# A change to a kernel

A Trainium2 kernel in Tile for eight cores. Each change is traced through the code before it is run; then its result is given, and at the end why.

## The inputs

From the reference program:

~~~python
kernel_name = 'mk_hybrid_d1_jaxref_r8_17b80a'
~~~

The reference program's inputs, by name, type and shape, before any split over the cores:

~~~text
L0_attn_a_x: bfloat16 [8, 256, 128]
L0_attn_a_norm_w: bfloat16 [128]
L0_attn_a_norm_b: bfloat16 [128]
L0_attn_a_W_in: bfloat16 [512, 128]
L0_attn_a_conv_w: bfloat16 [256, 4]
L0_attn_a_conv_b: bfloat16 [256]
L0_attn_a_W_dt: bfloat16 [256, 256]
L0_attn_a_b_dt: bfloat16 [256]
L0_attn_a_W_B: bfloat16 [16, 256]
L0_attn_a_W_C: bfloat16 [16, 256]
L0_attn_a_D: bfloat16 [256]
L0_attn_a_A_log: bfloat16 [256, 16]
L0_attn_a_W_out: bfloat16 [128, 256]
L0_attn_b_W_attn: bfloat16 [128, 384]
L0_attn_b_b_attn: bfloat16 [384]
L0_attn_b_W_proj: bfloat16 [128, 128]
L0_attn_b_b_proj: bfloat16 [128]
L0_ffn_Wr1: bfloat16 [128, 32]
L0_ffn_br1: bfloat16 [32]
L0_ffn_Wr2: bfloat16 [32, 8]
L0_ffn_br2: bfloat16 [8]
L0_ffn_Ws1: bfloat16 [128, 512]
L0_ffn_bs1: bfloat16 [512]
L0_ffn_Ws2: bfloat16 [512, 128]
L0_ffn_bs2: bfloat16 [128]
L0_ffn_We1: bfloat16 [8, 128, 512]
L0_ffn_be1: bfloat16 [8, 512]
L0_ffn_We2: bfloat16 [8, 512, 128]
L0_ffn_be2: bfloat16 [8, 128]
~~~

## The kernel

This version passes the check below.

~~~python
from concourse import bass, mybir
F32 = mybir.dt.float32
BF = mybir.dt.bfloat16
U32 = mybir.dt.uint32
AF = mybir.ActivationFunctionType
ALU = mybir.AluOpType
AX = mybir.AxisListType
EPS = 1e-5
NEG = -1.0e30
P = 128
NB = 2
def input_shard_spec():
    return {"L0_attn_a_x": (("core_a", "core_b", "hbm"), None, None)}
def kernel(tc, ins, outs):
    nc = tc.nc
    I = {k[3:]: v for k, v in ins.items()}
    out = outs[0]
    ctx = [
        tc.sbuf_pool(name="const", bufs=1),
        tc.sbuf_pool(name="work", bufs=2),
        tc.tile_pool(name="pss", bufs=8, space=bass.MemoryType.PSUM),
        tc.manual_schedule(engines={mybir.EngineType.Activation}),
    ]
    cp, wp, ps, _ = [c.__enter__() for c in ctx]
    def ct(shape, dt=BF, name=None):
        return cp.tile(shape, dt, name=name)
    def wt(shape, dt=BF, name=None, bufs=None):
        kw = {} if bufs is None else {"bufs": bufs}
        return wp.tile(shape, dt, name=name, tag=name, **kw)
    def sm(name):
        return ps.tile([P, 512], F32, name=name, tag="sm")
    mm = nc.tensor.matmul
    g = nc.gpsimd
    V = nc.vector
    S = nc.scalar
    flat = lambda ap: ap.rearrange("p a b -> p (a b)")
    def table(name):
        S.preload_act_table_set(name)
    EXPLN = "natural_log_exp_and_others"
    SILU = "silu_and_others"
    x_sb = ct([P, NB, P], name="x_sb")
    nc.sync.dma_start(out=x_sb[:], in_=I["attn_a_x"][0].rearrange("(b p) c -> p b c", p=P))
    w_in = ct([P, 4, P], name="w_in")
    nc.sync.dma_start(out=w_in[:], in_=I["attn_a_W_in"][:, :].rearrange("(m p) d -> p m d", p=P))
    w_dt = ct([P, 2, 256], name="w_dt")
    nc.sync.dma_start(out=w_dt[:], in_=I["attn_a_W_dt"][:, :].rearrange("(m p) d -> p m d", p=P))
    conv_w = ct([P, 2, 4], name="conv_w")
    S.dma_start(out=conv_w[:], in_=I["attn_a_conv_w"][:, :].rearrange("(m p) k -> p m k", p=P))
    a_log = ct([P, 2, 16], name="a_log")
    S.dma_start(out=a_log[:], in_=I["attn_a_A_log"][:, :].rearrange("(m p) n -> p m n", p=P))
    table(EXPLN)
    ones = ct([P, P], name="ones")
    V.memset(ones[:], 1.0)
    ident = ct([P, P], name="ident")
    g.affine_select(out=ident[:], in_=ones[:], compare_op=ALU.is_equal, fill=0.0, base=0,
                    pattern=[[-1, P]], channel_multiplier=1)
    def col2(key, name, eng):
        t = ct([P, 2], name=name)
        eng.dma_start(out=t[:], in_=I[key][:].rearrange("(m p) -> p m", p=P))
        return t
    nw = ct([P, 2], name="nw")
    g.dma_start(out=nw[:, 0:1], in_=I["attn_a_norm_w"][:].rearrange("(p o) -> p o", o=1))
    g.dma_start(out=nw[:, 1:2], in_=I["attn_a_norm_b"][:].rearrange("(p o) -> p o", o=1))
    conv_b = col2("attn_a_conv_b", "conv_b", g)
    b_dt = col2("attn_a_b_dt", "b_dt", g)
    Dv = col2("attn_a_D", "Dv", g)
    w_bc = ct([32, 256], name="w_bc")
    nc.sync.dma_start(out=w_bc[0:16, :], in_=I["attn_a_W_B"][:, :])
    nc.sync.dma_start(out=w_bc[16:32, :], in_=I["attn_a_W_C"][:, :])
    w_out = ct([P, 256], name="w_out")
    nc.sync.dma_start(out=w_out[:], in_=I["attn_a_W_out"][:, :])
    NW = 9 * 512 + 384 + 32
    wraw = ct([P, NW], name="wraw")
    wp0 = ct([P, NW], name="wp0")
    OA, OR = 9 * 512, 9 * 512 + 384
    nc.sync.dma_start(out=wraw[:, OR:OR + 32], in_=I["ffn_Wr1"][:, :])
    nc.sync.dma_start(out=wraw[:, 4096:4608], in_=I["ffn_Ws1"][:, :])
    for h in range(2):
        nc.sync.dma_start(out=wraw[:, h * 2048:h * 2048 + 2048].rearrange("c (e i) -> c e i", e=4),
                          in_=I["ffn_We1"][4 * h:4 * h + 4].rearrange("e c i -> c e i"))
    wr2 = ct([33, 8], name="wr2")
    nc.sync.dma_start(out=wr2[0:32, :], in_=I["ffn_Wr2"][:, :])
    nc.sync.dma_start(out=wr2[32:33, :], in_=I["ffn_br2"][:].rearrange("(o e) -> o e", o=1))
    w2 = ct([P, 9, 4, P], name="w2")
    nc.sync.dma_start(out=w2[:, 8], in_=I["ffn_Ws2"][:, :].rearrange("(m p) c -> p m c", p=P))
    for h in range(2):
        for e in range(4 * h, 4 * h + 4):
            nc.sync.dma_start(out=w2[:, e], in_=I["ffn_We2"][e].rearrange("(m p) c -> p m c", p=P))
    nc.sync.dma_start(out=wraw[:, OA:OA + 384], in_=I["attn_b_W_attn"][:, :])
    bias2 = ct([P, P], name="bias2")
    V.memset(bias2[:], 0.0)
    nc.sync.dma_start(out=bias2[0:8, :], in_=I["ffn_be2"][:, :])
    nc.sync.dma_start(out=bias2[8:9, :], in_=I["ffn_bs2"][:].rearrange("(o c) -> o c", o=1))
    w_pr = ct([P, P], name="w_pr")
    nc.sync.dma_start(out=w_pr[:], in_=I["attn_b_W_proj"][:, :])
    b_pr = ct([1, P], name="b_pr")
    nc.sync.dma_start(out=b_pr[:], in_=I["attn_b_b_proj"][:].rearrange("(o c) -> o c", o=1))
    ea = ct([P, 2, 16], name="ea")
    S.activation(out=ea[:], in_=a_log[:], func=AF.Exp)
    nega = ct([P, 2, 16], name="nega")
    g.tensor_scalar(out=nega[:], in0=ea[:], scalar1=-1.0, scalar2=0.0, op0=ALU.mult, op1=ALU.add)
    cwd = ct([P, 2, 4, P], name="cwd")
    wx = ct([P, 2, 4, P], name="wx")
    wz = ct([P, 2, P], name="wz")
    wo = ct([P, 2, P], name="wo")
    wdt = ct([P, 2, 256], name="wdt")
    wbc = ct([P, 2, 32], name="wbc")
    diagA = ct([P, 2, 16, P], name="diagA")
    diagD = ct([P, 2, P], name="diagD")
    def prep1():
        for i in range(2):
            V.tensor_tensor(out=cwd[:, i], in0=ident[:].unsqueeze(1).to_broadcast([P, 4, P]),
                            in1=conv_w[:, i].unsqueeze(2).to_broadcast([P, 4, P]), op=ALU.mult)
        for i in range(2):
            t = sm("pw")
            mm(t[:], lhsT=w_in[:, i, :], rhs=flat(cwd[:, i]), start=True, stop=True)
            V.tensor_copy(out=flat(wx[:, i]), in_=t[:])
        t = sm("pw")
        for i in range(2):
            mm(t[:, i * P:(i + 1) * P], lhsT=w_in[:, 2 + i, :], rhs=ident[:], start=True, stop=True)
        for kt in range(2):
            mm(t[:, 256 + kt * 32:288 + kt * 32], lhsT=w_bc[:, kt * P:kt * P + P], rhs=ident[0:32, 0:32], start=True, stop=True)
        V.tensor_copy(out=flat(wz[:]), in_=t[:, 0:256])
        V.tensor_copy(out=flat(wbc[:]), in_=t[:, 256:320])
        t = sm("pw")
        for kt in range(2):
            for mt in range(2):
                mm(t[:, kt * 256 + mt * P: kt * 256 + mt * P + P], lhsT=w_dt[:, mt, kt * P:kt * P + P], rhs=ident[:], start=True, stop=True)
        V.tensor_copy(out=flat(wdt[:]), in_=t[:])
    def prep_diagA(i, eng):
        for q in range(4):
            eng.tensor_tensor(out=diagA[:, i, 4 * q:4 * q + 4], in0=ident[:].unsqueeze(1).to_broadcast([P, 4, P]),
                              in1=nega[:, i, 4 * q:4 * q + 4].unsqueeze(2).to_broadcast([P, 4, P]), op=ALU.mult)
    def prep2():
        g.tensor_tensor(out=diagD[:], in0=ident[:].unsqueeze(1).to_broadcast([P, 2, P]),
                        in1=Dv[:].unsqueeze(2).to_broadcast([P, 2, P]), op=ALU.mult)
        t = sm("pw")
        for i in range(2):
            mm(t[:, i * P:(i + 1) * P], lhsT=w_out[:, i * P:(i + 1) * P], rhs=ident[:], start=True, stop=True)
        S.copy(out=flat(wo[:]), in_=t[:, 0:256])
    zeros = ct([P, P], name="zeros")
    maskq = ct([P, P], name="maskq")
    maskk = ct([P, P], name="maskk")
    sel4 = ct([P, 4, P], name="sel4")
    i4 = ct([P, 4], F32, name="i4")
    iota8 = ct([P, 8], F32, name="iota8")
    tmat = ct([P, P], name="tmat")
    def consts2():
        g.memset(zeros[:], 0.0)
        g.affine_select(out=maskq[:], in_=zeros[:], compare_op=ALU.is_ge, fill=NEG, base=0,
                        pattern=[[-1, P]], channel_multiplier=1)
        g.affine_select(out=maskk[:], in_=zeros[:], compare_op=ALU.is_ge, fill=NEG, base=0,
                        pattern=[[1, P]], channel_multiplier=-1)
        V.tensor_reduce(out=i4[:], in_=ident[:].rearrange("p (j r) -> p r j", j=4)[:, 0:4, :], op=ALU.add, axis=AX.X)
        g.tensor_copy(out=sel4[:], in_=i4[:].unsqueeze(2).to_broadcast([P, 4, P]))
        g.iota(iota8[:], pattern=[[1, 8]], base=0, channel_multiplier=0, allow_small_or_imprecise_dtypes=True)
        g.tensor_copy(out=tmat[:], in_=ident[:])
        g.memset(tmat[0:1, :], -1.0)
        g.memset(tmat[0:1, 0:1], 0.0)
        g.memset(q_pad[:], 0.0)
        g.memset(k_pad[:], 0.0)
        g.memset(mneg[:], 0.0)
        g.memset(wb[:], 0.0)
    def wprep(k):
        o = k * 512
        w = min(512, NW - o)
        t = sm("pwp")
        mm(t[:, 0:w], lhsT=tmat[:], rhs=wraw[:, o:o + w], start=True, stop=True)
        S.copy(out=wp0[:, o:o + w], in_=t[:, 0:w])
        if k < 8:
            src = I["ffn_be1"][k:k + 1, :]
        elif k == 8:
            src = I["ffn_bs1"][:].rearrange("(o i) -> o i", o=1)
        if k < 9:
            nc.sync.dma_start(out=wp0[0:1, o:o + w], in_=src)
        else:
            nc.sync.dma_start(out=wp0[0:1, OA:OA + 384], in_=I["attn_b_b_attn"][:].rearrange("(o c) -> o c", o=1))
            nc.sync.dma_start(out=wp0[0:1, OR:OR + 32], in_=I["ffn_br1"][:].rearrange("(o c) -> o c", o=1))
    xnT = ct([P, 3 + NB * P], name="xnT")
    V.memset(xnT[:, 0:3], 0.0)
    hlast = ct([P, 32], F32, name="hlast")
    q_pad = ct([P, 16, 32], name="q_pad")
    k_pad = ct([P, 16, 32], name="k_pad")
    mneg = ct([P, 4, 32], name="mneg")
    wb = ct([P, P], name="wb")
    v_aug = ct([P, NB, 16, 9], name="v_aug")
    V.memset(v_aug[:], 1.0)
    kT = ct([P, NB, 4, P], name="kT")
    onesr = ones[0:1, :]
    wall = ct([P, NB, 9], F32, name="wall")
    V.memset(wall[:], 1.0)
    hr = ct([33, NB, P], name="hr")
    V.memset(hr[32:33], 1.0)
    epsc = ct([P, 1], F32, name="epsc")
    V.memset(epsc[:], EPS)
    xns = [ct([P, P], name=f"xn{q}") for q in range(3)]
    for t in xns:
        V.memset(t[:, 0:1], 1.0)
    xn_next = [0]
    def stats(xin):
        st = wt([P, 6], F32, "st")
        V.bn_stats(out=st[:], in_=xin)
        mv = wt([P, 2], F32, "mv")
        V.bn_aggr(out=mv[:], in_=st[:])
        return mv
    def rsqrt(v):
        l = wt([P, 1], F32, "rsl", bufs=4)
        S.activation(out=l[:], in_=v, func=AF.Ln, bias=epsc[:])
        r = wt([P, 1], F32, "rsr", bufs=4)
        S.activation(out=r[:], in_=l[:], func=AF.Exp, scale=-0.5)
        return r
    def ln_T(xin):
        mv = stats(xin)
        r = rsqrt(mv[:, 1:2])
        xn = xns[xn_next[0] % 3]
        xn_next[0] += 1
        V.tensor_scalar(out=xn[:, 1:P], in0=xin[:, 1:P], scalar1=mv[:, 0:1], scalar2=r[:], op0=ALU.subtract, op1=ALU.mult)
        t = sm("pt")
        mm(t[:, 0:P], lhsT=xn[:], rhs=ident[:], start=True, stop=True)
        xT = wt([P, P], BF, "xT")
        S.copy(out=xT[:], in_=t[:, 0:P])
        return xT
    M = [dict() for _ in range(NB)]
    def mamba_ln(b):
        m = M[b]
        t0 = b * P
        xb = x_sb[:, b, :]
        mv = stats(xb)
        r1 = rsqrt(mv[:, 1:2])
        v1 = wt([P, 1], F32, "v1")
        V.tensor_scalar(out=v1[:], in0=mv[:, 1:2], scalar1=r1[:], scalar2=r1[:], op0=ALU.mult, op1=ALU.mult)
        r2 = rsqrt(v1[:])
        xc0 = wt([P, P], F32, "xc0")
        V.tensor_scalar(out=xc0[:], in0=xb, scalar1=mv[:, 0:1], scalar2=r1[:], op0=ALU.subtract, op1=ALU.mult)
        xn = wt([P, P], BF, "xn")
        V.tensor_scalar(out=xn[:], in0=xc0[:], scalar1=r2[:], scalar2=None, op0=ALU.mult)
        m["res"] = wt([P, P], F32, "res")
        g.tensor_tensor(out=m["res"][:], in0=xc0[:], in1=xb, op=ALU.add)
        t = sm("pt")
        mm(t[:, 0:P], lhsT=xn[:], rhs=ident[:], start=True, stop=True)
        V.tensor_scalar(out=xnT[:, 3 + t0:3 + t0 + P], in0=t[:, 0:P], scalar1=nw[:, 0:1], scalar2=nw[:, 1:2], op0=ALU.mult, op1=ALU.add)
    def mamba_in(b):
        m = M[b]
        t0 = b * P
        px = sm("px")
        for i in range(2):
            for k in range(4):
                mm(px[:, i * P:i * P + P], lhsT=wx[:, i, k, :], rhs=xnT[:, t0 + k:t0 + k + P], start=(k == 0), stop=(k == 3))
        for i in range(2):
            mm(px[:, 256 + i * P:256 + i * P + P], lhsT=wz[:, i, :], rhs=xnT[:, 3 + t0:3 + t0 + P], start=True, stop=True)
        xc = m["xc"] = wt([P, 2, P], BF, "xc")
        for i in range(2):
            S.activation(out=xc[:, i, :], in_=px[:, i * P:i * P + P], func=AF.Silu, bias=conv_b[:, i:i + 1])
        zs = m["zs"] = wt([P, 2, P], BF, "zs")
        S.activation(out=flat(zs[:]), in_=px[:, 256:512], func=AF.Silu)
    def mamba_dt(b):
        m = M[b]
        xc = m["xc"]
        pd = sm("pd")
        for mt in range(2):
            for kt in range(2):
                mm(pd[:, mt * P:mt * P + P], lhsT=wdt[:, kt, mt * P:mt * P + P], rhs=xc[:, kt, :], start=(kt == 0), stop=(kt == 1))
        pbt = sm("pbt")
        for kt in range(2):
            mm(pbt[:, 0:32], lhsT=xc[:, kt, :], rhs=wbc[:, kt, :], start=(kt == 0), stop=(kt == 1))
        uc = wt([P, 2, P], F32, "uc")
        for i in range(2):
            V.tensor_scalar(out=uc[:, i, :], in0=pd[:, i * P:i * P + P], scalar1=b_dt[:, i:i + 1], scalar2=40.0, op0=ALU.add, op1=ALU.min)
        bct = wt([P, 32], F32, "bct")
        V.tensor_copy(out=bct[:], in_=pbt[:, 0:32])
        eu = wt([P, 2, P], F32, "eu")
        S.activation(out=eu[:], in_=uc[:], func=AF.Exp)
        lu = wt([P, 2, P], F32, "lu")
        S.activation(out=lu[:], in_=eu[:], func=AF.Ln, bias=1.0)
        dt = m["dt"] = wt([P, 2, P], BF, "dt")
        for i in range(2):
            V.scalar_tensor_tensor(out=dt[:, i, :], in0=pd[:, i * P:i * P + P], scalar=b_dt[:, i:i + 1], in1=lu[:, i, :], op0=ALU.add, op1=ALU.max)
        dtx = wt([P, 2, P], BF, "dtx")
        V.tensor_tensor(out=dtx[:], in0=dt[:], in1=xc[:], op=ALU.mult)
        if b > 0:
            ad0 = wt([P, 2, 16], F32, "ad0")
            V.tensor_tensor(out=ad0[:], in0=nega[:], in1=dt[:, :, 0:1].to_broadcast([P, 2, 16]), op=ALU.mult)
            m["a0"] = wt([P, 2, 16], F32, "a0")
            S.activation(out=m["a0"][:], in_=ad0[:], func=AF.Exp)
        V.memset(dt[:, :, 0:1], 1.0e30)
        t = sm("pdt")
        for i in range(2):
            mm(t[:, i * P:i * P + P], lhsT=dtx[:, i, :], rhs=ident[:], start=True, stop=True)
        dxt = m["dxt"] = wt([P, 2, P], BF, "dxt")
        V.tensor_copy(out=flat(dxt[:]), in_=t[:, 0:256])
        m["dB"] = wt([P, 16, P], BF, "dB")
        m["dC"] = wt([P, 16, P], BF, "dC")
        for q in range(4):
            (V if b == 0 else g).tensor_tensor(out=m["dB"][:, 4 * q:4 * q + 4], in0=ident[:].unsqueeze(1).to_broadcast([P, 4, P]),
                            in1=bct[:, 4 * q:4 * q + 4].unsqueeze(2).to_broadcast([P, 4, P]), op=ALU.mult)
            g.tensor_tensor(out=m["dC"][:, 4 * q:4 * q + 4], in0=ident[:].unsqueeze(1).to_broadcast([P, 4, P]),
                            in1=bct[:, 16 + 4 * q:20 + 4 * q].unsqueeze(2).to_broadcast([P, 4, P]), op=ALU.mult)
        m["Cb"] = wt([P, 16, P], BF, "Cb")
        m["at"] = {}
    def mamba_exp(b, q, i):
        m = M[b]
        pa = sm("pa")
        for k in range(4):
            mm(pa[:, k * P:k * P + P], lhsT=diagA[:, i, 4 * q + k, :], rhs=m["dt"][:, i, :], start=True, stop=True)
        at = m["at"][(q, i)] = wt([P, 512], F32, "at", bufs=16)
        S.activation(out=at[:], in_=pa[:], func=AF.Exp)
    def mamba_cb(b, q):
        m = M[b]
        t = sm("pcb")
        mm(t[:], lhsT=ones[:], rhs=flat(m["dC"][:, 4 * q:4 * q + 4]), start=True, stop=True)
        S.copy(out=flat(m["Cb"][:, 4 * q:4 * q + 4]), in_=t[:])
    def mamba_scan(b, q, i):
        m = M[b]
        if "py" not in m:
            m["py"] = sm("py")
            if b > 0:
                m["a0h"] = wt([P, 2, 16], BF, "a0h")
        py = m["py"]
        pbx = sm("pbx")
        mm(pbx[:], lhsT=m["dxt"][:, i, :], rhs=flat(m["dB"][:, 4 * q:4 * q + 4]), start=True, stop=(b == 0))
        if b > 0:
            s = slice(4 * q, 4 * q + 4)
            g.tensor_tensor(out=m["a0h"][:, i, s], in0=m["a0"][:, i, s], in1=hlast[:].rearrange("p (i n) -> p i n", i=2)[:, i, s], op=ALU.mult)
            mm(pbx[:].rearrange("p (n t) -> p n t", n=4)[:, :, 0], lhsT=ident[:], rhs=m["a0h"][:, i, s], start=False, stop=True)
        h = wt([P, 4, P], BF, "h", bufs=4)
        V.tensor_tensor_scan(out=flat(h[:]), data0=m["at"][(q, i)][:], data1=pbx[:], initial=0.0, op0=ALU.mult, op1=ALU.add)
        if b + 1 < NB:
            g.tensor_copy(out=hlast[:, i * 16 + 4 * q:i * 16 + 4 * q + 4].unsqueeze(2), in_=h[:, :, P - 1:P])
        hc = wt([P, 4, P], BF, "hc", bufs=4)
        V.tensor_tensor(out=hc[:], in0=h[:], in1=m["Cb"][:, 4 * q:4 * q + 4], op=ALU.mult)
        m.setdefault("hc", {})[(q, i)] = hc
        if q == 3 and False:
            pass
    def mamba_y(b, q, i):
        m = M[b]
        py, hc = m["py"], m["hc"][(q, i)]
        for k in range(4):
            mm(py[:, i * P:i * P + P], lhsT=ident[:], rhs=hc[:, k, :], start=(q == 0 and k == 0), stop=False)
        if q == 3:
            mm(py[:, i * P:i * P + P], lhsT=diagD[:, i, :], rhs=m["xc"][:, i, :], start=False, stop=True)
    def mamba_out(b):
        m = M[b]
        yg = wt([P, 2, P], BF, "yg")
        V.tensor_tensor(out=flat(yg[:]), in0=m["py"][:, 0:256], in1=flat(m["zs"][:]), op=ALU.mult)
        po = sm("po")
        for i in range(2):
            mm(po[:, 0:P], lhsT=yg[:, i, :], rhs=wo[:, i, :], start=(i == 0), stop=(i == 1))
        x1 = wt([P, P], F32, "x1")
        V.tensor_tensor(out=x1[:], in0=po[:, 0:P], in1=m["res"][:], op=ALU.add)
        return x1
    def ffn_pre(b, xin):
        xT = ln_T(xin[:])
        t = sm("prt")
        mm(t[0:32, 0:P], lhsT=wp0[:, OR:OR + 32], rhs=xT[:], start=True, stop=True)
        V.tensor_scalar(out=hr[0:32, b, :], in0=t[0:32, 0:P], scalar1=0.0, scalar2=None, op0=ALU.max)
        mm(t[:, 256:264], lhsT=hr[:, b, :], rhs=wr2[:], start=True, stop=True)
        lg = wt([P, 8], F32, "lg")
        V.tensor_copy(out=lg[:], in_=t[:, 256:264])
        mx = wt([P, 8], F32, "mx")
        ix = wt([P, 8], U32, "ix")
        V.max_with_indices(out_max=mx[:], out_indices=ix[:], in_=lg[:])
        ixf = wt([P, 2], F32, "ixf")
        V.tensor_copy(out=ixf[:], in_=ix[:, 0:2])
        mn = wt([P, 1], F32, "mn")
        V.tensor_scalar(out=mn[:], in0=mx[:, 0:1], scalar1=-1.0, scalar2=None, op0=ALU.mult)
        ee = wt([P, 8], F32, "ee")
        ss = wt([P, 1], F32, "ss")
        S.activation(out=ee[:], in_=mx[:], func=AF.Exp, bias=mn[:], accum_out=ss[:])
        rs = wt([P, 1], F32, "rs")
        V.reciprocal(out=rs[:], in_=ss[:])
        dg = wt([P, 1], F32, "dg")
        V.scalar_tensor_tensor(out=dg[:], in0=ee[:, 1:2], scalar=1.0, in1=rs[:], op0=ALU.subtract, op1=ALU.mult)
        eg = wt([P, 1], F32, "eg")
        S.activation(out=eg[:], in_=dg[:], func=AF.Exp, scale=0.5)
        w12 = wt([P, 2], F32, "w12")
        e1 = wt([P, 1], F32, "e1")
        V.tensor_scalar(out=e1[:], in0=eg[:], scalar1=1.0, scalar2=None, op0=ALU.add)
        V.reciprocal(out=w12[:, 0:1], in_=e1[:])
        V.tensor_tensor(out=w12[:, 1:2], in0=w12[:, 0:1], in1=eg[:], op=ALU.mult)
        wv = wall[:, b, :]
        ta = wt([P, 8], F32, "ta")
        V.tensor_scalar(out=ta[:], in0=iota8[:], scalar1=ixf[:, 0:1], scalar2=w12[:, 0:1], op0=ALU.is_equal, op1=ALU.mult)
        tb = wt([P, 8], F32, "tb")
        V.tensor_scalar(out=tb[:], in0=iota8[:], scalar1=ixf[:, 1:2], scalar2=w12[:, 1:2], op0=ALU.is_equal, op1=ALU.mult)
        V.tensor_tensor(out=wv[:, 0:8], in0=ta[:], in1=tb[:], op=ALU.add)
        V.tensor_copy(out=wb[:, 0:9], in_=wv)
        t2 = sm("pwt")
        mm(t2[:, 0:P], lhsT=wb[:], rhs=ident[:], start=True, stop=True)
        wT = wt([P, P], BF, "wT")
        V.tensor_copy(out=wT[:], in_=t2[:, 0:P])
        return xT, wT, wv
    def ffn_main(b, xin, pre, name):
        xT, wT, wv = pre
        xo = xin
        order = list(range(8)) + [8]
        for k, e in enumerate(order):
            ph = sm("ph")
            for c in range(4):
                mm(ph[:, c * P:c * P + P], lhsT=wp0[:, e * 512 + c * P:e * 512 + c * P + P], rhs=xT[:], start=True, stop=True)
            hT = wt([P, 4, P], BF, "hT", bufs=4)
            S.activation(out=flat(hT[:]), in_=ph[:], func=AF.Silu)
            po = sm("pe")
            for c in range(4):
                mm(po[:, 0:P], lhsT=hT[:, c, :], rhs=w2[:, e, c, :], start=(c == 0), stop=(c == 3 and e != 8))
            if k == 8:
                xn = wt([P, P], F32, name)
            else:
                xn = wt([P, P], F32, "xa", bufs=4)
            if e == 8:
                mm(po[:, 0:P], lhsT=wT[:], rhs=bias2[:], start=False, stop=True)
                V.tensor_tensor(out=xn[:], in0=po[:, 0:P], in1=xo[:], op=ALU.add)
            else:
                V.scalar_tensor_tensor(out=xn[:], in0=po[:, 0:P], scalar=wv[:, e:e + 1], in1=xo[:], op0=ALU.mult, op1=ALU.add)
            xo = xn
        return xo
    def attn(b, xin):
        xT = ln_T(xin[:])
        pq = sm("pq")
        mm(pq[:, 0:384], lhsT=xT[:], rhs=wp0[:, OA:OA + 384], start=True, stop=True)
        S.mul(out=q_pad[:, :, 0:8], in_=pq[:, 0:128].rearrange("p (h d) -> p h d", h=16), mul=8.0 ** -0.5)
        V.tensor_copy(out=k_pad[:, :, 0:8], in_=pq[:, 128:256].rearrange("p (h d) -> p h d", h=16))
        S.copy(out=v_aug[:, b, :, 0:8], in_=pq[:, 256:384].rearrange("p (h d) -> p h d", h=16))
        qT = wt([P, 4, P], BF, "qT")
        for src, dst, cpy in ((q_pad, qT[:], V.tensor_copy), (k_pad, kT[:, b], S.copy)):
            t = sm("ptq")
            for gq in range(4):
                mm(t[:, gq * P:gq * P + P], lhsT=flat(src[:, gq * 4:gq * 4 + 4, :]), rhs=ident[:], start=True, stop=True)
            cpy(out=flat(dst), in_=t[:])
        mxs = []
        for kb in range(b + 1):
            m = wt([P, 4, 4], F32, f"m{kb}")
            for j in range(4):
                t = sm("psq")
                if kb == b:
                    mm(t[:].rearrange("p (a k) -> p a k", a=4), lhsT=ident[:], rhs=maskq[:].unsqueeze(1).to_broadcast([P, 4, P]), start=True, stop=False)
                for gq in range(4):
                    o = gq * P
                    mm(t[:, o:o + P], lhsT=qT[32 * j:32 * j + 32, gq, :], rhs=kT[32 * j:32 * j + 32, kb, gq, :], start=(kb != b), stop=(kb != b or gq == 3))
                V.tensor_reduce(out=m[:, j, :], in_=t[:].rearrange("p (g k) -> p g k", g=4), op=ALU.max, axis=AX.X)
            mxs.append(m)
        if b > 0:
            mt = wt([P, 4, 4], F32, "mt")
            V.tensor_tensor(out=mt[:], in0=mxs[0][:], in1=mxs[1][:], op=ALU.max)
        else:
            mt = mxs[0]
        V.tensor_scalar(out=mneg[:, :, 0:4], in0=mt[:], scalar1=-1.0, scalar2=None, op0=ALU.mult)
        t = sm("ptm")
        mm(t[:, 0:P], lhsT=flat(mneg[:]), rhs=ident[:], start=True, stop=True)
        mT = wt([P, P], BF, "mT")
        V.tensor_copy(out=mT[:], in_=t[:, 0:P])
        pts = []
        for kb in range(b + 1):
            pT = wt([P, 4, 4, P], BF, f"pT{kb}")
            for j in range(4):
                t = sm("pst")
                if kb == b:
                    mm(t[:].rearrange("p (a k) -> p a k", a=4), lhsT=ident[:], rhs=maskk[:].unsqueeze(1).to_broadcast([P, 4, P]), start=True, stop=False)
                for gq in range(4):
                    o = gq * P
                    mm(t[:, o:o + P], lhsT=kT[32 * j:32 * j + 32, kb, gq, :], rhs=qT[32 * j:32 * j + 32, gq, :], start=(kb != b), stop=False)
                    mm(t[:, o:o + P], lhsT=sel4[32 * j:32 * j + 32, gq, :], rhs=mT[32 * j:32 * j + 32, :], start=False, stop=(kb != b or gq == 3))
                S.activation(out=flat(pT[:, j]), in_=t[:], func=AF.Exp)
            pts.append(pT)
        pav = sm("pav")
        for j in range(4):
            for gq in range(4):
                hh = gq * 4 + j
                for kb in range(b + 1):
                    mm(pav[:, hh * 9:hh * 9 + 9], lhsT=pts[kb][:, j, gq, :], rhs=v_aug[:, kb, hh, :], start=(kb == 0), stop=(kb == b))
        pv = pav[:, 0:144].rearrange("p (h d) -> p h d", d=9)
        rc = wt([P, 16, 1], F32, "rc")
        V.reciprocal(out=rc[:], in_=pv[:, :, 8:9])
        ya = wt([P, 16, 8], BF, "ya")
        V.tensor_tensor(out=ya[:], in0=pv[:, :, 0:8], in1=rc[:].to_broadcast([P, 16, 8]), op=ALU.mult)
        t = sm("pty")
        mm(t[:, 0:P], lhsT=flat(ya[:]), rhs=ident[:], start=True, stop=True)
        yT = wt([P, P], BF, "yT")
        V.tensor_copy(out=yT[:], in_=t[:, 0:P])
        pp = sm("ppr")
        mm(pp[:, 0:P], lhsT=yT[:], rhs=w_pr[:], start=True, stop=False)
        mm(pp[:, 0:P], lhsT=onesr, rhs=b_pr[:], start=False, stop=True)
        x3 = wt([P, P], F32, "x3")
        V.tensor_tensor(out=x3[:], in0=pp[:, 0:P], in1=xin[:], op=ALU.add)
        return x3
    mine = ct([P, NB, P], name="mine")
    every = ct([P, 8, NB, P], name="every")
    mamba_ln(0)
    prep1()
    mamba_ln(1)
    prep_diagA(0, V)
    table(SILU)
    mamba_in(0)
    mamba_in(1)
    table(EXPLN)
    mamba_dt(0)
    prep_diagA(1, g)
    consts2()
    prep2()
    ex = lambda b, i, q: mamba_exp(b, q, i)
    for i in range(2):
        for q in range(4):
            mamba_exp(0, q, i)
            if i == 0:
                mamba_cb(0, q)
    mamba_dt(1)
    for i in range(2):
        for q in range(4):
            mamba_scan(0, q, i)
            mamba_y(0, q, i)
    for i in range(2):
        for q in range(4):
            mamba_exp(1, q, i)
            if i == 0:
                mamba_cb(1, q)
    for k in [9, 8, 0, 1, 2, 3, 4, 5, 6, 7]:
        wprep(k)
    x1 = mamba_out(0)
    pre = ffn_pre(0, x1)
    table(SILU)
    x2 = ffn_main(0, x1, pre, "x2")
    table(EXPLN)
    x3 = attn(0, x2)
    pre0 = ffn_pre(0, x3)
    for i in range(2):
        for q in range(4):
            mamba_scan(1, q, i)
            mamba_y(1, q, i)
    table(SILU)
    x40 = ffn_main(0, x3, pre0, "x4")
    V.tensor_copy(out=mine[:, 0, :], in_=x40[:])
    table(EXPLN)
    x1 = mamba_out(1)
    pre1 = ffn_pre(1, x1)
    table(SILU)
    x2 = ffn_main(1, x1, pre1, "x2")
    table(EXPLN)
    x3 = attn(1, x2)
    pre1 = ffn_pre(1, x3)
    table(SILU)
    x41 = ffn_main(1, x3, pre1, "x4")
    V.tensor_copy(out=mine[:, 1, :], in_=x41[:])
    ev = every[:].rearrange("p r b c -> p r (b c)")
    mi = mine[:].rearrange("p b c -> p (b c)")
    with tc.collective(replica_groups=[list(range(8))], shared_outs=[ev], sems=1) as cc:
        (recv,) = cc.sems
        cc.remote_dma_broadcast_einops(ev, mi, remote_sem=recv, repeat="R p f -> S p R f")
        cc.wait_inc(recv, 16, acquire=[ev])
    for b in range(NB):
        nc.sync.dma_start(out=out[:, b * P:b * P + P, :].rearrange("r p c -> p r c"), in_=every[:, :, b, :])
    for c in reversed(ctx):
        c.__exit__(None, None, None)
~~~

## The check

Each version is built for the chip and then run in the instruction-level simulator with its race detector on. The run must end, and the outputs must be finite and agree with the reference within bounds. A version can fail by a data race, a semaphore race, a deadlock, NaN or inf, wrong values, a read of memory that it has not written, or a refusal by the build. The simulator fills memory that was never written with NaN and refuses most reads of bytes that still belong to an earlier tile. Tile gives a tile its slot at its first write; tiles of one tag take their slots in the order in which the code first writes them, while other ready work may be reordered; a deadlock over slots is found when the kernel is built.

## Change 1, to the kernel above

~~~diff
--- before.py
+++ after.py
@@ -18,7 +18,7 @@
     ctx = [
         tc.sbuf_pool(name="const", bufs=1),
         tc.sbuf_pool(name="work", bufs=2),
-        tc.tile_pool(name="pss", bufs=8, space=bass.MemoryType.PSUM),
+        tc.tile_pool(name="pss", bufs=1, space=bass.MemoryType.PSUM),
         tc.manual_schedule(engines={mybir.EngineType.Activation}),
     ]
     cp, wp, ps, _ = [c.__enter__() for c in ctx]
@@ -28,7 +28,9 @@
         kw = {} if bufs is None else {"bufs": bufs}
         return wp.tile(shape, dt, name=name, tag=name, **kw)
     def sm(name):
-        return ps.tile([P, 512], F32, name=name, tag="sm")
+        return ps.tile([P, 512], F32, name=name, tag="sm", bufs=4)
+    def mb(name):
+        return ps.tile([P, 512], F32, name=name, tag="mb", bufs=3)
     mm = nc.tensor.matmul
     g = nc.gpsimd
     V = nc.vector
@@ -182,7 +184,7 @@
     q_pad = ct([P, 16, 32], name="q_pad")
     k_pad = ct([P, 16, 32], name="k_pad")
     mneg = ct([P, 4, 32], name="mneg")
-    wb = ct([P, P], name="wb")
+    wb = ct([P, NB, P], name="wb")
     v_aug = ct([P, NB, 16, 9], name="v_aug")
     V.memset(v_aug[:], 1.0)
     kT = ct([P, NB, 4, P], name="kT")
@@ -209,17 +211,6 @@
         r = wt([P, 1], F32, "rsr", bufs=4)
         S.activation(out=r[:], in_=l[:], func=AF.Exp, scale=-0.5)
         return r
-    def ln_T(xin):
-        mv = stats(xin)
-        r = rsqrt(mv[:, 1:2])
-        xn = xns[xn_next[0] % 3]
-        xn_next[0] += 1
-        V.tensor_scalar(out=xn[:, 1:P], in0=xin[:, 1:P], scalar1=mv[:, 0:1], scalar2=r[:], op0=ALU.subtract, op1=ALU.mult)
-        t = sm("pt")
-        mm(t[:, 0:P], lhsT=xn[:], rhs=ident[:], start=True, stop=True)
-        xT = wt([P, P], BF, "xT")
-        S.copy(out=xT[:], in_=t[:, 0:P])
-        return xT
     M = [dict() for _ in range(NB)]
     def mamba_ln(b):
         m = M[b]
@@ -242,7 +233,7 @@
     def mamba_in(b):
         m = M[b]
         t0 = b * P
-        px = sm("px")
+        px = mb("px")
         for i in range(2):
             for k in range(4):
                 mm(px[:, i * P:i * P + P], lhsT=wx[:, i, k, :], rhs=xnT[:, t0 + k:t0 + k + P], start=(k == 0), stop=(k == 3))
@@ -299,38 +290,37 @@
         m["at"] = {}
     def mamba_exp(b, q, i):
         m = M[b]
-        pa = sm("pa")
+        pa = mb("pa")
         for k in range(4):
             mm(pa[:, k * P:k * P + P], lhsT=diagA[:, i, 4 * q + k, :], rhs=m["dt"][:, i, :], start=True, stop=True)
         at = m["at"][(q, i)] = wt([P, 512], F32, "at", bufs=16)
         S.activation(out=at[:], in_=pa[:], func=AF.Exp)
     def mamba_cb(b, q):
         m = M[b]
-        t = sm("pcb")
+        t = mb("pcb")
         mm(t[:], lhsT=ones[:], rhs=flat(m["dC"][:, 4 * q:4 * q + 4]), start=True, stop=True)
         S.copy(out=flat(m["Cb"][:, 4 * q:4 * q + 4]), in_=t[:])
-    def mamba_scan(b, q, i):
+    def mamba_bx(b, q, i):
         m = M[b]
         if "py" not in m:
-            m["py"] = sm("py")
+            m["py"] = ps.tile([P, 512], F32, name="py", tag="py", bufs=1)
+            m["pbx"], m["hc"] = {}, {}
             if b > 0:
                 m["a0h"] = wt([P, 2, 16], BF, "a0h")
-        py = m["py"]
-        pbx = sm("pbx")
+        pbx = m["pbx"][(q, i)] = mb("pbx")
         mm(pbx[:], lhsT=m["dxt"][:, i, :], rhs=flat(m["dB"][:, 4 * q:4 * q + 4]), start=True, stop=(b == 0))
         if b > 0:
             s = slice(4 * q, 4 * q + 4)
             g.tensor_tensor(out=m["a0h"][:, i, s], in0=m["a0"][:, i, s], in1=hlast[:].rearrange("p (i n) -> p i n", i=2)[:, i, s], op=ALU.mult)
             mm(pbx[:].rearrange("p (n t) -> p n t", n=4)[:, :, 0], lhsT=ident[:], rhs=m["a0h"][:, i, s], start=False, stop=True)
+    def mamba_scan(b, q, i):
+        m = M[b]
         h = wt([P, 4, P], BF, "h", bufs=4)
-        V.tensor_tensor_scan(out=flat(h[:]), data0=m["at"][(q, i)][:], data1=pbx[:], initial=0.0, op0=ALU.mult, op1=ALU.add)
+        V.tensor_tensor_scan(out=flat(h[:]), data0=m["at"][(q, i)][:], data1=m["pbx"][(q, i)][:], initial=0.0, op0=ALU.mult, op1=ALU.add)
         if b + 1 < NB:
             g.tensor_copy(out=hlast[:, i * 16 + 4 * q:i * 16 + 4 * q + 4].unsqueeze(2), in_=h[:, :, P - 1:P])
-        hc = wt([P, 4, P], BF, "hc", bufs=4)
+        hc = m["hc"][(q, i)] = wt([P, 4, P], BF, "hc", bufs=4)
         V.tensor_tensor(out=hc[:], in0=h[:], in1=m["Cb"][:, 4 * q:4 * q + 4], op=ALU.mult)
-        m.setdefault("hc", {})[(q, i)] = hc
-        if q == 3 and False:
-            pass
     def mamba_y(b, q, i):
         m = M[b]
         py, hc = m["py"], m["hc"][(q, i)]
@@ -348,73 +338,112 @@
         x1 = wt([P, P], F32, "x1")
         V.tensor_tensor(out=x1[:], in0=po[:, 0:P], in1=m["res"][:], op=ALU.add)
         return x1
-    def ffn_pre(b, xin):
-        xT = ln_T(xin[:])
+    def ln_a(xin):
+        mv = stats(xin[:])
+        return xin, mv, rsqrt(mv[:, 1:2])
+    def ln_b(st):
+        xin, mv, r = st
+        xn = xns[xn_next[0] % 3]
+        xn_next[0] += 1
+        V.tensor_scalar(out=xn[:, 1:P], in0=xin[:, 1:P], scalar1=mv[:, 0:1], scalar2=r[:], op0=ALU.subtract, op1=ALU.mult)
+        t = sm("pt")
+        mm(t[:, 0:P], lhsT=xn[:], rhs=ident[:], start=True, stop=True)
+        xT = wt([P, P], BF, "xT")
+        V.tensor_copy(out=xT[:], in_=t[:, 0:P])
+        return xT
+    def router(b, xT, R):
         t = sm("prt")
         mm(t[0:32, 0:P], lhsT=wp0[:, OR:OR + 32], rhs=xT[:], start=True, stop=True)
         V.tensor_scalar(out=hr[0:32, b, :], in0=t[0:32, 0:P], scalar1=0.0, scalar2=None, op0=ALU.max)
+        yield
         mm(t[:, 256:264], lhsT=hr[:, b, :], rhs=wr2[:], start=True, stop=True)
         lg = wt([P, 8], F32, "lg")
         V.tensor_copy(out=lg[:], in_=t[:, 256:264])
         mx = wt([P, 8], F32, "mx")
         ix = wt([P, 8], U32, "ix")
         V.max_with_indices(out_max=mx[:], out_indices=ix[:], in_=lg[:])
+        mn = wt([P, 1], F32, "mn")
+        V.tensor_scalar(out=mn[:], in0=mx[:, 0:1], scalar1=-0.5, scalar2=None, op0=ALU.mult)
+        yield
+        th = wt([P, 8], F32, "th")
+        S.activation(out=th[:], in_=mx[:], func=AF.Tanh, bias=mn[:], scale=0.5)
         ixf = wt([P, 2], F32, "ixf")
         V.tensor_copy(out=ixf[:], in_=ix[:, 0:2])
-        mn = wt([P, 1], F32, "mn")
-        V.tensor_scalar(out=mn[:], in0=mx[:, 0:1], scalar1=-1.0, scalar2=None, op0=ALU.mult)
+        de = wt([P, 8], F32, "de")
+        V.tensor_scalar(out=de[:], in0=th[:], scalar1=-1.0, scalar2=1.0, op0=ALU.mult, op1=ALU.add)
+        rd = wt([P, 8], F32, "rd")
+        V.reciprocal(out=rd[:], in_=de[:])
         ee = wt([P, 8], F32, "ee")
         ss = wt([P, 1], F32, "ss")
-        S.activation(out=ee[:], in_=mx[:], func=AF.Exp, bias=mn[:], accum_out=ss[:])
+        V.scalar_tensor_tensor(out=ee[:], in0=th[:], scalar=1.0, in1=rd[:], op0=ALU.add, op1=ALU.mult)
+        V.tensor_reduce(out=ss[:], in_=ee[:], op=ALU.add, axis=AX.X)
         rs = wt([P, 1], F32, "rs")
         V.reciprocal(out=rs[:], in_=ss[:])
         dg = wt([P, 1], F32, "dg")
         V.scalar_tensor_tensor(out=dg[:], in0=ee[:, 1:2], scalar=1.0, in1=rs[:], op0=ALU.subtract, op1=ALU.mult)
-        eg = wt([P, 1], F32, "eg")
-        S.activation(out=eg[:], in_=dg[:], func=AF.Exp, scale=0.5)
+        yield
+        tg = wt([P, 1], F32, "tg")
+        S.activation(out=tg[:], in_=dg[:], func=AF.Tanh, scale=-0.25)
         w12 = wt([P, 2], F32, "w12")
-        e1 = wt([P, 1], F32, "e1")
-        V.tensor_scalar(out=e1[:], in0=eg[:], scalar1=1.0, scalar2=None, op0=ALU.add)
-        V.reciprocal(out=w12[:, 0:1], in_=e1[:])
-        V.tensor_tensor(out=w12[:, 1:2], in0=w12[:, 0:1], in1=eg[:], op=ALU.mult)
+        V.tensor_scalar(out=w12[:, 0:1], in0=tg[:], scalar1=0.5, scalar2=0.5, op0=ALU.mult, op1=ALU.add)
+        V.tensor_scalar(out=w12[:, 1:2], in0=tg[:], scalar1=-0.5, scalar2=0.5, op0=ALU.mult, op1=ALU.add)
         wv = wall[:, b, :]
         ta = wt([P, 8], F32, "ta")
         V.tensor_scalar(out=ta[:], in0=iota8[:], scalar1=ixf[:, 0:1], scalar2=w12[:, 0:1], op0=ALU.is_equal, op1=ALU.mult)
         tb = wt([P, 8], F32, "tb")
         V.tensor_scalar(out=tb[:], in0=iota8[:], scalar1=ixf[:, 1:2], scalar2=w12[:, 1:2], op0=ALU.is_equal, op1=ALU.mult)
         V.tensor_tensor(out=wv[:, 0:8], in0=ta[:], in1=tb[:], op=ALU.add)
-        V.tensor_copy(out=wb[:, 0:9], in_=wv)
+        R["wv"] = wv
+        yield
+        g.tensor_copy(out=wb[:, b, 0:9], in_=wv)
+        yield
         t2 = sm("pwt")
-        mm(t2[:, 0:P], lhsT=wb[:], rhs=ident[:], start=True, stop=True)
-        wT = wt([P, P], BF, "wT")
+        mm(t2[:, 0:P], lhsT=wb[:, b, :], rhs=ident[:], start=True, stop=True)
+        wT = R["wT"] = wt([P, P], BF, "wT")
         V.tensor_copy(out=wT[:], in_=t2[:, 0:P])
-        return xT, wT, wv
-    def ffn_main(b, xin, pre, name):
-        xT, wT, wv = pre
+    def ffn(b, st, name, R, last=False):
+        xin = st[0]
+        xT = ln_b(st)
+        yield
+        rt = router(b, xT, R)
+        order = list(range(9))
+        hT, po = {}, {}
         xo = xin
-        order = list(range(8)) + [8]
-        for k, e in enumerate(order):
-            ph = sm("ph")
-            for c in range(4):
-                mm(ph[:, c * P:c * P + P], lhsT=wp0[:, e * 512 + c * P:e * 512 + c * P + P], rhs=xT[:], start=True, stop=True)
-            hT = wt([P, 4, P], BF, "hT", bufs=4)
-            S.activation(out=flat(hT[:]), in_=ph[:], func=AF.Silu)
-            po = sm("pe")
-            for c in range(4):
-                mm(po[:, 0:P], lhsT=hT[:, c, :], rhs=w2[:, e, c, :], start=(c == 0), stop=(c == 3 and e != 8))
-            if k == 8:
-                xn = wt([P, P], F32, name)
-            else:
-                xn = wt([P, P], F32, "xa", bufs=4)
-            if e == 8:
-                mm(po[:, 0:P], lhsT=wT[:], rhs=bias2[:], start=False, stop=True)
-                V.tensor_tensor(out=xn[:], in0=po[:, 0:P], in1=xo[:], op=ALU.add)
-            else:
-                V.scalar_tensor_tensor(out=xn[:], in0=po[:, 0:P], scalar=wv[:, e:e + 1], in1=xo[:], op0=ALU.mult, op1=ALU.add)
-            xo = xn
-        return xo
-    def attn(b, xin):
-        xT = ln_T(xin[:])
+        for k in range(12):
+            if k < 9:
+                e = order[k]
+                ph = sm("ph")
+                for c in range(4):
+                    mm(ph[:, c * P:c * P + P], lhsT=wp0[:, e * 512 + c * P:e * 512 + c * P + P], rhs=xT[:], start=True, stop=True)
+                hT[k] = wt([P, 4, P], BF, "hT", bufs=6)
+                S.activation(out=flat(hT[k][:]), in_=ph[:], func=AF.Silu)
+            next(rt, None)
+            if k >= 2 and k - 2 < 9:
+                e = order[k - 2]
+                po[k - 2] = ps.tile([P, 512], F32, name="pe", tag="sm", bufs=4)
+                for c in range(4):
+                    mm(po[k - 2][:, 0:P], lhsT=hT[k - 2][:, c, :], rhs=w2[:, e, c, :], start=(c == 0), stop=(c == 3 and e != 8))
+                if e == 8:
+                    mm(po[k - 2][:, 0:P], lhsT=R["wT"][:], rhs=bias2[:], start=False, stop=True)
+            if k >= 3:
+                kk = k - 3
+                e = order[kk]
+                if kk == 8 and last:
+                    xn = mine[:, b, :]
+                else:
+                    xt = wt([P, P], F32, name if kk == 8 else "xa", bufs=2 if kk == 8 else 4)
+                    xn = xt[:]
+                if e == 8:
+                    V.tensor_tensor(out=xn, in0=po[kk][:, 0:P], in1=xo[:], op=ALU.add)
+                else:
+                    V.scalar_tensor_tensor(out=xn, in0=po[kk][:, 0:P], scalar=R["wv"][:, e:e + 1], in1=xo[:], op0=ALU.mult, op1=ALU.add)
+                xo = xn
+            yield
+        R["x"] = None if last else xt
+    def attn(b, st, R):
+        xin = st[0]
+        xT = ln_b(st)
+        yield
         pq = sm("pq")
         mm(pq[:, 0:384], lhsT=xT[:], rhs=wp0[:, OA:OA + 384], start=True, stop=True)
         S.mul(out=q_pad[:, :, 0:8], in_=pq[:, 0:128].rearrange("p (h d) -> p h d", h=16), mul=8.0 ** -0.5)
@@ -426,6 +455,7 @@
             for gq in range(4):
                 mm(t[:, gq * P:gq * P + P], lhsT=flat(src[:, gq * 4:gq * 4 + 4, :]), rhs=ident[:], start=True, stop=True)
             cpy(out=flat(dst), in_=t[:])
+            yield
         mxs = []
         for kb in range(b + 1):
             m = wt([P, 4, 4], F32, f"m{kb}")
@@ -437,6 +467,7 @@
                     o = gq * P
                     mm(t[:, o:o + P], lhsT=qT[32 * j:32 * j + 32, gq, :], rhs=kT[32 * j:32 * j + 32, kb, gq, :], start=(kb != b), stop=(kb != b or gq == 3))
                 V.tensor_reduce(out=m[:, j, :], in_=t[:].rearrange("p (g k) -> p g k", g=4), op=ALU.max, axis=AX.X)
+                yield
             mxs.append(m)
         if b > 0:
             mt = wt([P, 4, 4], F32, "mt")
@@ -448,6 +479,7 @@
         mm(t[:, 0:P], lhsT=flat(mneg[:]), rhs=ident[:], start=True, stop=True)
         mT = wt([P, P], BF, "mT")
         V.tensor_copy(out=mT[:], in_=t[:, 0:P])
+        yield
         pts = []
         for kb in range(b + 1):
             pT = wt([P, 4, 4, P], BF, f"pT{kb}")
@@ -460,6 +492,7 @@
                     mm(t[:, o:o + P], lhsT=kT[32 * j:32 * j + 32, kb, gq, :], rhs=qT[32 * j:32 * j + 32, gq, :], start=(kb != b), stop=False)
                     mm(t[:, o:o + P], lhsT=sel4[32 * j:32 * j + 32, gq, :], rhs=mT[32 * j:32 * j + 32, :], start=False, stop=(kb != b or gq == 3))
                 S.activation(out=flat(pT[:, j]), in_=t[:], func=AF.Exp)
+                yield
             pts.append(pT)
         pav = sm("pav")
         for j in range(4):
@@ -467,6 +500,7 @@
                 hh = gq * 4 + j
                 for kb in range(b + 1):
                     mm(pav[:, hh * 9:hh * 9 + 9], lhsT=pts[kb][:, j, gq, :], rhs=v_aug[:, kb, hh, :], start=(kb == 0), stop=(kb == b))
+        yield
         pv = pav[:, 0:144].rearrange("p (h d) -> p h d", d=9)
         rc = wt([P, 16, 1], F32, "rc")
         V.reciprocal(out=rc[:], in_=pv[:, :, 8:9])
@@ -474,6 +508,7 @@
         V.tensor_tensor(out=ya[:], in0=pv[:, :, 0:8], in1=rc[:].to_broadcast([P, 16, 8]), op=ALU.mult)
         t = sm("pty")
         mm(t[:, 0:P], lhsT=flat(ya[:]), rhs=ident[:], start=True, stop=True)
+        yield
         yT = wt([P, P], BF, "yT")
         V.tensor_copy(out=yT[:], in_=t[:, 0:P])
         pp = sm("ppr")
@@ -481,9 +516,33 @@
         mm(pp[:, 0:P], lhsT=onesr, rhs=b_pr[:], start=False, stop=True)
         x3 = wt([P, P], F32, "x3")
         V.tensor_tensor(out=x3[:], in0=pp[:, 0:P], in1=xin[:], op=ALU.add)
-        return x3
+        R["x"] = x3
     mine = ct([P, NB, P], name="mine")
     every = ct([P, 8, NB, P], name="every")
+    def run(*gens):
+        live = [list(p) for p in gens]
+        while live:
+            for p in list(live):
+                for _ in range(p[1]):
+                    try:
+                        next(p[0])
+                    except StopIteration:
+                        live.remove(p)
+                        break
+    chunks = [(i, q) for i in range(2) for q in range(4)]
+    def scan_thread(b, extra=None):
+        i, q = chunks[0]
+        mamba_bx(b, q, i)
+        for c, (i, q) in enumerate(chunks):
+            if c + 1 < 8:
+                mamba_bx(b, chunks[c + 1][1], chunks[c + 1][0])
+            if extra is not None:
+                extra(c)
+            mamba_scan(b, q, i)
+            if c > 0:
+                mamba_y(b, chunks[c - 1][1], chunks[c - 1][0])
+            yield
+        mamba_y(b, q, i)
     mamba_ln(0)
     prep1()
     mamba_ln(1)
@@ -496,49 +555,51 @@
     prep_diagA(1, g)
     consts2()
     prep2()
-    ex = lambda b, i, q: mamba_exp(b, q, i)
-    for i in range(2):
-        for q in range(4):
-            mamba_exp(0, q, i)
+    ms = tc.manual_schedule(engines={mybir.EngineType.PE, mybir.EngineType.DVE})
+    ms.__enter__()
+    def exps(b, c):
+        if c < 8:
+            i, q = chunks[c]
+            mamba_exp(b, q, i)
             if i == 0:
-                mamba_cb(0, q)
-    mamba_dt(1)
-    for i in range(2):
-        for q in range(4):
-            mamba_scan(0, q, i)
-            mamba_y(0, q, i)
-    for i in range(2):
-        for q in range(4):
-            mamba_exp(1, q, i)
-            if i == 0:
-                mamba_cb(1, q)
-    for k in [9, 8, 0, 1, 2, 3, 4, 5, 6, 7]:
-        wprep(k)
-    x1 = mamba_out(0)
-    pre = ffn_pre(0, x1)
+                mamba_cb(b, q)
+    exps(0, 0)
+    exps(0, 1)
+    wk = [9, 8, 0, 1, 2, 3, 4, 5, 6, 7]
+    def extra0(c):
+        exps(0, c + 2)
+        if c == 2:
+            mamba_dt(1)
+        if c >= 3:
+            wprep(wk[2 * (c - 3)])
+            wprep(wk[2 * (c - 3) + 1])
+    run((scan_thread(0, extra0), 1))
+    for c in range(8):
+        exps(1, c)
+    def threadA(R):
+        x1 = mamba_out(0)
+        st = ln_a(x1)
+        table(SILU)
+        yield
+        yield from ffn(0, st, "x2", R)
+        table(EXPLN)
+        st = ln_a(R["x"])
+        yield
+        yield from attn(0, st, R)
+    R0, R1 = {}, {}
+    run((threadA(R0), 3), (scan_thread(1), 1))
+    x1 = mamba_out(1)
+    st0 = ln_a(R0["x"])
+    st1 = ln_a(x1)
     table(SILU)
-    x2 = ffn_main(0, x1, pre, "x2")
+    run((ffn(1, st1, "x2", R1), 1), (ffn(0, st0, "x4", R0, last=True), 1))
     table(EXPLN)
-    x3 = attn(0, x2)
-    pre0 = ffn_pre(0, x3)
-    for i in range(2):
-        for q in range(4):
-            mamba_scan(1, q, i)
-            mamba_y(1, q, i)
+    st = ln_a(R1["x"])
+    run((attn(1, st, R1), 1))
+    st = ln_a(R1["x"])
     table(SILU)
-    x40 = ffn_main(0, x3, pre0, "x4")
-    V.tensor_copy(out=mine[:, 0, :], in_=x40[:])
-    table(EXPLN)
-    x1 = mamba_out(1)
-    pre1 = ffn_pre(1, x1)
-    table(SILU)
-    x2 = ffn_main(1, x1, pre1, "x2")
-    table(EXPLN)
-    x3 = attn(1, x2)
-    pre1 = ffn_pre(1, x3)
-    table(SILU)
-    x41 = ffn_main(1, x3, pre1, "x4")
-    V.tensor_copy(out=mine[:, 1, :], in_=x41[:])
+    run((ffn(1, st, "x4", R1, last=True), 1))
+    ms.__exit__(None, None, None)
     ev = every[:].rearrange("p r b c -> p r (b c)")
     mi = mine[:].rearrange("p b c -> p (b c)")
     with tc.collective(replica_groups=[list(range(8))], shared_outs=[ev], sems=1) as cc:
~~~

### Trace

1. The diff, hunk by hunk.
 - Pool `pss`: default bufs 1. Tag "sm" has 4 buffers, new tag "mb" 3, and later tag "py" 1.
 - `wb` becomes [P, NB, P].
 - `ln_T` goes and is split into `ln_a` and `ln_b`.
 - `px`, `pa`, `pcb`, `pbx` move to "mb".
 - `mamba_scan` is split into `mamba_bx` and `mamba_scan`; `py` has its own tag.
 - `ffn_pre`/`ffn_main` become the generators `router` and `ffn`. Tanh replaces Exp; "hT" goes to 6 buffers.
 - `attn` becomes a generator ending in `R["x"] = x3`.
 - `run` and `scan_thread` are new.
 - The main sequence is interleaved, with PE and DVE also put under `manual_schedule`.

2. PSUM space. A [P, 512] F32 tile is 2048 bytes per partition, one bank. 4 + 3 + 1 = 8 banks, and the Trainium skill gives 8 per partition. It fits exactly, with nothing at the default bufs=1 under another tag: `pe` names tag "sm" explicitly.

3. Does "mb" run out in the first scan? At c=0, `pbx` for chunks 0 and 1 are held. `exps(0, 2)` then writes `pa` (third bank), whose Exp is emitted at once, and then `pcb`, which can take the bank freed by that earlier Exp. `mamba_scan` of chunk 0 then frees its bank. At c=3, `pbx` 3 and 4 are held and `pa` of chunk 5 takes the third. At c=6, `exps(0, 8)` is skipped by `if c < 8`; `pbx` 6 and 7 are held. Every release wanted is by an instruction earlier in the code, so three buffers suffice.

4. Are the scan inputs present? `exps(0, 0)` and `exps(0, 1)` precede the thread; step c issues chunk c+2, so `at` for chunk c always exists. `Cb` comes from chunks 0 to 3, with i=0. "at" has 16 buffers for 8 + 8 tiles. `hc` of chunk c is read at step c+1, within its 4 buffers. The trailing `mamba_y(b, q, i)` uses chunk 7, which is (1, 3), and so issues the final `diagD` product.

5. The state carried across blocks: `hlast` is written by `g.tensor_copy` in each scan of block 0. `mamba_bx(1, ...)` is first called in the second `run`, after all eight, and reads it on the same tracked tile. `m["a0"]` comes from `mamba_dt(1)` at c == 2. Both are produced in time.

6. "py" has one bank. `py` of block 0 is last read by `mamba_out(0)`, in the first `next` of `threadA`, which `run` lists first with weight 3. `py` of block 1 is first written by `mamba_y` in the second trip of `scan_thread(1)`. The read precedes the write in code, and the in-order PE write can wait on it.
 The accumulation: `start=(q == 0 and k == 0)` for i=1 clears the bits of the bank, but chunks run i=0 to completion first. The skill says only bits clear and data stays, so the i=0 sum survives.

7. `mamba_dt(1)` in the middle of the scan: `pd`, `pbt`, `pdt` take at most three of the four "sm" banks, and `wprep` starts only at c=3. Its work tiles have two buffers for two blocks. `wk[2*(c-3)]` and the next cover indices 0 to 9 for c=3 to 7, so all of `wp0` is written before any `ffn`.

8. The router timing in one `ffn`. k=0 writes `prt` and `hr`; k=1 logits and `mx`; k=2 `th` to `dg`; k=3 sets `R["wv"]`; k=4 the GpSimd copy into `wb`; k=5 `R["wT"]`. The first use of `R["wv"]` is at k=3 with kk=0, after `next(rt, None)` in that trip. `R["wT"]` is used at k=10, e == 8. No missing key. The GpSimd copy is SBUF to SBUF, so it is legal.

9. Does the Tanh rewrite give the same numbers? `th = tanh((x - max)/2)` since the bias is -0.5 max and the scale 0.5; (1+th)/(1-th) = exp(x - max), with the denominator between 1 and 2, so no division by zero. The weights: 1/(1+exp(dg/2)) = 0.5 + 0.5 tanh(-dg/4), and its complement. Both match. Whether "silu_and_others" holds tanh is not printed; the skill says the back end puts a load before an activation that needs one. Ln and Exp in `ln_a` all come before `table(SILU)`.

10. "sm" with two interleaved `ffn` generators. At a middle trip, k=6, each holds one `po` across the yield. `ph` is transient, its Silu emitted at once. `po[4]` is written while `po[3]` and the other thread's `po` are held: three banks, four available. At k=0 and 1 both `prt` tiles and one `ph` are held, also three; no `po` exists until k=2. At k=5 two `po` plus `pwt` make three. Would strict rotation be a trouble? The scheduler allocates from a free pool, so a freed bank out of order is usable.

11. Work tags with both threads. "hT": after one thread writes hT[k] and reads hT[k-2] it keeps two; the other then has three at most, five of 6. "xa": three of 4. "xT", "wT", "mv" and the router tiles: two live, two buffers. "mv" is allocated for `st0` and then `st1`, both read by `ln_b` before another is written. "x2", "x3", "x1": at most two live. The last expert writes `mine[:, b, :]`, and `xt` at kk=8 otherwise is the named tile that `R["x"]` receives.

12. `threadA` beside `scan_thread(1)`: the attention tiles are in "sm", while the scan uses "mb" and "py". In attention only `pav` or `pty` crosses a yield, one at a time. `q_pad`, `k_pad`, `mneg` are used by the two `attn` calls in succession. `wb[:, b, :]` is a full [P, P] operand, zeroed in `consts2`; its two halves are disjoint.

13. In-order PE, DVE and ACT: is there a wait on something later in code? Every operand and every needed slot was found released by earlier code, so code order itself is a valid schedule. Semaphores are generated by the scheduler; no manual wait was removed, and the collective is untouched.

14. Weighing: no certain fault was found. The riskiest new access is the two-thread use of four "sm" banks, closed by `po[kk]` being read in the very next trip and Silu being emitted straight after `ph`. What remains is the unseen content of the Silu table set and the builder's handling of nested manual schedules. The forecast is that the version passes.

Verdict before the run: it passes the check (chance of passing: 82 in 100).

### Result

The version passed the check.

## Why change 1 passed

A near version deadlocked:

~~~text
concourse.bass_interp.DeadlockException: Deadlock detected!
Tile pbt_452 (needed by I-453, InstMatmult from kernel.py::256) is waiting for a slot of tag 'mb' of pool 'pss' (bufs=3); all of that tag's slots are held by pbx_417, pbx_438, pd_447.
If the tiles on a line above must be live at the same time, raise bufs= for their tag or give some of them another tag.
Core 0, ins I-454, InstMatmult from kernel.py::256 deadlocked waiting for instruction I-453, InstMatmult from kernel.py::256 to start in instruction I-454
Core 0, ins I-459, InstTensorCopy from kernel.py::261 deadlocked waiting for instruction I-454, InstMatmult from kernel.py::256 to complete in instruction I-459
[cut]
~~~

From that version to this one:

~~~diff
--- before.py
+++ after.py
@@ -185,5 +185,5 @@
     k_pad = ct([P, 16, 32], name="k_pad")
     mneg = ct([P, 4, 32], name="mneg")
-    wb = ct([P, P], name="wb")
+    wb = ct([P, NB, P], name="wb")
     v_aug = ct([P, NB, 16, 9], name="v_aug")
     V.memset(v_aug[:], 1.0)
@@ -248,9 +248,9 @@
         m = M[b]
         xc = m["xc"]
-        pd = mb("pd")
+        pd = sm("pd")
         for mt in range(2):
             for kt in range(2):
                 mm(pd[:, mt * P:mt * P + P], lhsT=wdt[:, kt, mt * P:mt * P + P], rhs=xc[:, kt, :], start=(kt == 0), stop=(kt == 1))
-        pbt = mb("pbt")
+        pbt = sm("pbt")
         for kt in range(2):
             mm(pbt[:, 0:32], lhsT=xc[:, kt, :], rhs=wbc[:, kt, :], start=(kt == 0), stop=(kt == 1))
@@ -275,5 +275,5 @@
             S.activation(out=m["a0"][:], in_=ad0[:], func=AF.Exp)
         V.memset(dt[:, :, 0:1], 1.0e30)
-        t = mb("pdt")
+        t = sm("pdt")
         for i in range(2):
             mm(t[:, i * P:i * P + P], lhsT=dtx[:, i, :], rhs=ident[:], start=True, stop=True)
@@ -376,5 +376,6 @@
         ee = wt([P, 8], F32, "ee")
         ss = wt([P, 1], F32, "ss")
-        V.scalar_tensor_tensor(out=ee[:], in0=th[:], scalar=1.0, in1=rd[:], op0=ALU.add, op1=ALU.mult, accum_out=ss[:])
+        V.scalar_tensor_tensor(out=ee[:], in0=th[:], scalar=1.0, in1=rd[:], op0=ALU.add, op1=ALU.mult)
+        V.tensor_reduce(out=ss[:], in_=ee[:], op=ALU.add, axis=AX.X)
         rs = wt([P, 1], F32, "rs")
         V.reciprocal(out=rs[:], in_=ss[:])
@@ -395,8 +396,8 @@
         R["wv"] = wv
         yield
-        g.tensor_copy(out=wb[:, 0:9], in_=wv)
+        g.tensor_copy(out=wb[:, b, 0:9], in_=wv)
         yield
         t2 = sm("pwt")
-        mm(t2[:, 0:P], lhsT=wb[:], rhs=ident[:], start=True, stop=True)
+        mm(t2[:, 0:P], lhsT=wb[:, b, :], rhs=ident[:], start=True, stop=True)
         wT = R["wT"] = wt([P, P], BF, "wT")
         V.tensor_copy(out=wT[:], in_=t2[:, 0:P])
~~~

The deciding place is trip c == 2 of `scan_thread(0, extra0)`. `mamba_bx` runs one chunk ahead, so the `pbx` tiles of chunks 2 and 3 hold two of the three "mb" banks. `extra0` then calls `mamba_dt(1)` before `mamba_scan` of chunk 2, the reader that frees the first of them.

The line that keeps it right is `pd = sm("pd")`, with `pbt = sm("pbt")` beside it. Tag "sm" has four banks and carries nothing across this trip. `pd` and `pbt` are live together, because `V.scalar_tensor_tensor` reads `pd` after `pbt` is written; `pdt` comes after both have been read.

The near version had `mb("pd")` and `mb("pbt")`. Its message says `pbt_452` waits for "mb" (bufs=3) while `pbx_417, pbx_438, pd_447` hold all three; the two `pbx` are, by code order, those of chunks 2 and 3. The matmul I-454 and the copy I-459 then wait behind it. `pbx` could be freed only by a scan placed later in code, and PE and DVE are both under `manual_schedule`.

The deciding rule, from the message, is that tiles of one tag live at the same time may not outnumber its bufs.

The trace in hindsight. The forecast was right. Step 7 decided it: at c == 2 it put `pd`, `pbt` and `pdt` in "sm", within four banks; in code order only two of them are live at once, so its "at most three" holds as a bound. Step 3 ran trips 0, 3 and 6 for "mb" and left out trip 2, the one where the near version stuck; its total of three still holds there. Step 14 named the two-thread use of "sm" as riskiest, although the tighter place was "mb". Step 9 on the contents of the Silu set and step 14 on nested manual schedules rested on unseen matter; the pass settles the second for the checker only, and a chip run was not run.

To carry over. When work is moved into the middle of a loop that runs one chunk ahead, and engines are kept in code order, count for each PSUM tag the tiles held at the very trip where the moved call sits, including those whose freeing reader comes after it.
